# A change to a kernel

A Trainium2 kernel in raw Bass. Each change is traced through the code before it is run; then its result is given, and at the end why.

## The inputs

From the reference program:

~~~python
kernel_name = 'mk_decoder_postln_d1_seqx_r8_f72ed7'
~~~

The reference program's inputs, by name, type and shape:

~~~text
x: float32 [16, 64, 128]
ctx_1024: float32 [16, 64, 128]
L0_attn_W1: float32 [128, 384]
L0_attn_b1: float32 [384]
L0_attn_W2: float32 [128, 128]
L0_attn_b2: float32 [128]
L0_xattn_wq: float32 [128, 128]
L0_xattn_bq: float32 [128]
L0_xattn_wk: float32 [128, 128]
L0_xattn_bk: float32 [128]
L0_xattn_wv: float32 [128, 128]
L0_xattn_bv: float32 [128]
L0_xattn_wo: float32 [128, 128]
L0_xattn_bo: float32 [128]
L0_ffn_norm1_w: float32 [128]
L0_ffn_Wq: float32 [128, 128]
L0_ffn_Wk: float32 [128, 32]
L0_ffn_Wv: float32 [128, 32]
L0_ffn_Wo: float32 [128, 128]
L0_ffn_norm2_w: float32 [128]
L0_ffn_router_w: float32 [128, 8]
L0_ffn_router_b: float32 [8]
L0_ffn_W1: float32 [8, 128, 512]
L0_ffn_b1: float32 [8, 512]
L0_ffn_W2: float32 [8, 128, 512]
L0_ffn_b2: float32 [8, 512]
L0_ffn_W3: float32 [8, 512, 128]
L0_ffn_b3: float32 [8, 128]
~~~

## The kernel

This version passes the check below. Parts that the changes do not touch are left out, as marked.

~~~python
from contextlib import ExitStack
import numpy as np
import concourse.bass as bass
from concourse import mybir
F32 = mybir.dt.float32
BF16 = mybir.dt.bfloat16
I32 = mybir.dt.int32
ALU = mybir.AluOpType
ACT = mybir.ActivationFunctionType
AX = mybir.AxisListType
P = 128
D = 128
S = 64
B = 16
NT = B * S // P
HD = 8
NP = 8
FF = 512
NE = 8
SCALE = float(HD) ** -0.5
STAGES = 3
STEPS = STAGES * NT
RT_EXP = 12
LN_EPS = 1e-5
RMS_EPS = 1e-6
NG = 26
NJ = 24
C_ID = 0
C_I2 = C_ID + P
C_MASK = C_I2 + S
C_COS = C_MASK + 512
C_SIN = C_COS + D
C_MA = C_SIN + D
C_M8 = C_MA + 2
C_IOTA = C_M8 + NP
C_TRI = C_IOTA + P
C_J = C_TRI + P
C_K = C_J + NG
C_LT = C_K + NE
C_P = C_LT + NE * NE
C_T = C_P + 1
C_ORD = C_T + 2 * NT
C_END = C_ORD + NE
def decoder_kernel(nc, t_in, consts, out):
    ctx = ExitStack()
    with ctx:
        def sb(name, shape, dt=F32):
            return ctx.enter_context(nc.sbuf_tensor(name, shape, dt))
        def sem(name):
            return ctx.enter_context(nc.semaphore(name))
        bank = [ctx.enter_context(nc.psum_tensor(f"bank{i}", [P, 512], F32)) for i in range(8)]
        ps_score = [bank[0], bank[1]]
        ps_pt = [bank[2], bank[3]]
        ps_xt, ps_qkv, ps_o, ps_y = bank[4], bank[5], bank[6], bank[7]
        ps_v = ps_xt[:, 2 * P:3 * P]
        cst = sb("cst", [P, C_END])
        ident = cst[:, C_ID:C_ID + P]
        fold2 = cst[:, C_I2:C_I2 + S]
        mask_a = cst[:, C_MA:C_MA + 2]
        mask_p = cst[:, C_M8:C_M8 + NP]
        ident_bf = sb("ident_bf", [P, P], BF16)
        mask_bf = sb("mask_bf", [P, 512], BF16)
# ... lines 63 to 71 left out
        wx_raw = sb("wx_raw", [P, 4, D])
        wkv_raw = sb("wkv_raw", [P, 2, 32])
        w_q = sb("w_q", [P, 3, D])
        w_k = sb("w_k", [P, 3, D])
        w_v = sb("w_v", [P, 3, D])
        w_o = sb("w_o", [P, 3, D])
        bias_col = sb("bias_col", [P, 3, 3])
        bias_qa = sb("bias_qa", [P, 3, 2])
        bias_row = sb("bias_row", [P, 2, D])
        w_norm = sb("w_norm", [P, 2, D])
        rope_c = sb("rope_c", [P, D])
        rope_s = sb("rope_s", [P, D])
        xt = sb("xt", [P, 2, 2, P])
        q2 = sb("q2", [P, 3, 2, 2, S])
        kt = sb("kt", [P, 2, P])
        k2 = sb("k2", [P, 3, 2, NP, S])
        vbd = sb("vbd", [P, 4, 2, 4, 2, 17])
        s_sb = sb("s_sb", [P, 2, 512])
        p_sb = sb("p_sb", [P, 2, 512])
        pt_sb = sb("pt_sb", [P, 2, 512])
        smax = sb("smax", [P, 2, NP])
        rsum = sb("rsum", [P, 2, 2 * NP])
        o_sb = sb("o_sb", [P, 2, 2, NP, 2, HD])
        ot_sb = sb("ot_sb", [P, 2, P])
        res = sb("res", [P, 2, D])
        stats = sb("stats", [P, 2, 6])
        mv = sb("mv", [P, 2, 2])
        rstd = sb("rstd", [P, 2, 4])
        half_neg = sb("half_neg", [P, 1])
        all_in = sb("all_in", [P, 1])
        rope_a = sb("rope_a", [P, D])
        rope_b = sb("rope_b", [P, D])
        sq = sb("sq", [P, D])
        w1 = sb("w1", [P, NE, FF])
        w2 = sb("w2", [P, NE, FF])
        w3 = sb("w3", [P, NE, 4, D])
        rw = sb("rw", [P, NE])
        rb = sb("rb", [P, NE])
        b_raw = sb("b_raw", [NE, 2 * FF + D])
        b_hi = sb("b_hi", [NE, 2 * FF + D], BF16)
        b_mid = sb("b_mid", [NE, 2 * FF + D], BF16)
        b_lo = sb("b_lo", [NE, 2 * FF + D], BF16)
        b_row = sb("b_row", [3, NE, 2 * FF + D], BF16)
        xm = sb("xm", [P, NT, D])
        xmt = sb("xmt", [P, NT, D])
        logit = sb("logit", [P, NT, NE])
        rt = sb("rt", [P, 8, NT, NE])
        rv = sb("rv", [P, 8, NT])
        sel = sb("sel", [P, NT, NE], BF16)
        tri_bf = sb("tri_bf", [P, P], BF16)
        iota_bf = sb("iota_bf", [P, P], BF16)
        all1_bf = sb("all1_bf", [P, P], BF16)
        over = sb("over", [P, NE, NE])
        n_tiles = sb("n_tiles", [P, NE])
        first = sb("first", [P, NE])
        ex_f = sb("ex_f", [1, NJ, NE])
# ... lines 128 to 130 left out
        last_i = sb("last_i", [1, 2], I32)
        dest = sb("dest", [P, NT, NE])
        slot_f = sb("slot_f", [P, 2, NT])
        slot_i = sb("slot_i", [P, 2, NT], I32)
        part_i = sb("part_i", [P, 2, 2 * NT], I32)
        part_f = sb("part_f", [P, 2, 2 * NT])
        lo_hot = sb("lo_hot", [P, 2 * NT, P], BF16)
        hi_hot = sb("hi_hot", [P, 2 * NT, NG])
        hi_p = sb("hi_p", [P, 2 * NT, NG], BF16)
        hi_t = sb("hi_t", [P, 2 * NT, NG], BF16)
        tok_i = sb("tok_i", [P, NG], I32)
        xs = sb("xs", [P, 2, P])
        xgt = sb("xgt", [P, 2, P])
# ... lines 144 to 168 left out
        c_bqa = sem("c_bqa")
        c_rope = sem("c_rope")
        c_resb = sem("c_resb")
        c_bparts = sem("c_bparts")
        c_half = sem("c_half")
        c_hot = sem("c_hot")
        pe_wx = sem("pe_wx")
# ... lines 176 to 212 left out
        d_rt = sem("d_rt")
        a_rt = sem("a_rt")
        pe_rank = sem("pe_rank")
        pe_tok = sem("pe_tok")
        d_sel = sem("d_sel")
        d_ex = sem("d_ex")
        d_xs = sem("d_xs")
        d_hot = sem("d_hot")
        d_tok = sem("d_tok")
        xm_out = sem("xm_out")
        y_zero = sem("y_zero")
        y_out_s = sem("y_out_s")
        g_all = sem("g_all")
        g_gather = sem("g_gather")
# ... lines 227 to 238 left out
        xm_d = nc.dram_tensor("xm_scratch", (NT * P, D), F32, kind="Internal").ap()
        y_d = nc.dram_tensor("y_scratch", (NJ * P, D), F32, kind="Internal").ap()
        block = ctx.enter_context(nc.Block())
        def rstd_sum(n):
            return mv[:, n % 2, 0:1]
        def cnt_rs(n):
            return n + 1 if n < NT else (NT + 2 * (n - NT + 1) if n < 2 * NT else 3 * NT + (n - 2 * NT + 1))
        @block.sync
        def _(sp):
# ... lines 248 to 250 left out
            sp.dma_start(w_o[:, 0, :], t_in["L0_attn_W2"]).then_inc(in_w, 16)
            b1 = t_in["L0_attn_b1"].rearrange("(h c d) -> c h d", c=3, d=HD)
            for c in range(3):
                sp.dma_start(bias_col[:, 0, c:c + 1], b1[c].rearrange("h (d u) -> h d u", u=1)).then_inc(in_b, 16)
            for c, n in enumerate(("bq", "bk", "bv")):
                sp.dma_start(bias_col[:, 1, c:c + 1],
                             t_in["L0_xattn_" + n].rearrange("(d u) -> d u", u=1)).then_inc(in_b, 16)
# ... lines 258 to 264 left out
            sp.dma_start(rb[:, :], t_in["L0_ffn_router_b"].rearrange("(a e) -> a e", a=1)
                         .to_broadcast([P, NE])).then_inc(in_moe, 16)
            sp.wait_ge(c_bparts, 5)
            for k, part in enumerate((b_hi, b_mid, b_lo)):
                sp.dma_start(b_row[k:k + 1, :, :], part[:, :]).then_inc(in_brow, 16)
            sp.wait_ge(c_zero, 7)
            sp.dma_start(y_d.rearrange("(a q) e -> q a e", q=P), eo[:, :, :]).then_inc(y_zero, 16)
# ... lines 272 to 274 left out
            sp.wait_ge(y_zero, 16)
            sp.wait_ge(d_ex, 1)
            last = sp.value_load(last_i[0:1, 0:1], min_val=NT - 1, max_val=NJ // 2 - 1)
            with sp.Fori(0, last + 1) as i:
                sp.wait_ge(d_eo, 2 * i + 2)
                sp.dma_start(y_d.rearrange("(a q) e -> q a e", q=P)[:, bass.ds(i * 2, 2), :],
                             eo[:, bass.ds(i * 2, 2), :]).then_inc(y_out_s, 16)
            for t in range(NT):
                sp.wait_ge(d_fin, t + 1)
                sp.dma_start(out.rearrange(tiles, c=2)[:, t, :], y_out[:, t, :]).then_inc(out_done, 16)
            sp.wait_ge(out_done, 16 * NT)
        MOE_LOADS = 16 * (2 + NE + 2)
        @block.gpsimd
        def _(pool):
            g = nc.gpsimd
            g.memset(half_neg[:, :], -0.5).then_inc(c_half, 1)
            pool.wait_ge(in_cst, 16)
            pool.wait_ge(in_w, 32)
            wv = w_raw[:, :].rearrange("e (h c d) -> e c h d", c=3, d=HD)
            for c, w in enumerate((w_q, w_k, w_v)):
                g.tensor_copy(w[:, 0, :].rearrange("e (h d) -> e h d", d=HD), wv[:, c]).then_inc(c_wq, 1)
            pool.wait_ge(in_b, 96)
            pool.wait_ge(c_zero, 6)
            for s in range(3):
                for a in range(2):
                    g.tensor_tensor(bias_qa[:, s, a:a + 1], bias_col[:, s, 0:1], mask_a[:, a:a + 1],
                                    ALU.mult).then_inc(c_bqa, 1)
            def first_residual():
                pool.wait_ge(in_x, 16)
                pool.wait_ge(in_w3rd, 16 * 11)
                g.tensor_tensor(res_b[:, 0, :, :], x_tok[:, :, :],
                                bias_row[:, 0:1, :].to_broadcast([P, NT, D]), ALU.add).then_inc(c_resb, 1)
            def late_setup():
                g.tensor_tensor(rope_c[:, :], cst[:, C_COS:C_COS + D], w_norm[:, 0, :], ALU.mult).then_inc(c_rope, 1)
                g.tensor_tensor(rope_s[:, :], cst[:, C_SIN:C_SIN + D], w_norm[:, 0, :], ALU.mult).then_inc(c_rope, 1)
                for i, w in enumerate((w_k, w_v)):
                    g.tensor_copy(w[:, 2, :].rearrange("e (g r d) -> e g r d", r=4, d=HD),
                                  wkv_raw[:, i, :].rearrange("e (g u d) -> e g u d", u=1, d=HD)
                                  .to_broadcast([P, 4, 4, HD])).then_inc(c_wq, 1)
                g.tensor_copy(b_hi[:, :], b_raw[:, :]).then_inc(c_bparts, 1)
                pool.wait_ge(c_bparts, 1)
                g.tensor_tensor(b_raw[:, :], b_raw[:, :], b_hi[:, :], ALU.subtract).then_inc(c_bparts, 1)
                pool.wait_ge(c_bparts, 2)
                g.tensor_copy(b_mid[:, :], b_raw[:, :]).then_inc(c_bparts, 1)
                pool.wait_ge(c_bparts, 3)
                g.tensor_tensor(b_raw[:, :], b_raw[:, :], b_mid[:, :], ALU.subtract).then_inc(c_bparts, 1)
                pool.wait_ge(c_bparts, 4)
                g.tensor_copy(b_lo[:, :], b_raw[:, :]).then_inc(c_bparts, 1)
            def expand_keys(n):
                pool.wait_ge(a_k, n + 1)
                if n >= 3:
                    pool.wait_ge(pe_s, 2 * (n - 2))
                g.tensor_tensor(
                    k2[:, n % 3, :, :, :],
                    kt[:, n % 2, :].rearrange("c (b u k) -> c b u k", b=2, u=1).to_broadcast([P, 2, NP, S]),
                    mask_p.rearrange("c (v p u) -> c v p u", v=1, u=1).to_broadcast([P, 2, NP, S]),
                    ALU.mult).then_inc(g_k2, 1)
            links = [0]
            def link():
                links[0] += 1
                pool.wait_ge(g_rq, links[0])
            def row_scale(n):
                s, i = n // NT, n % 2
                r = rstd[:, i, :]
                if s < 2:
                    pool.wait_ge(d_mv, n + 1)
                    if n >= 2:
                        pool.wait_ge(d_x, n - 1)
                        if n - 2 >= NT:
                            pool.wait_ge(d_ra, 2 * (n - 2 - NT + 1))
                    g.tensor_scalar(r[:, 0:1], mv[:, i, 1:2], LN_EPS, None, ALU.add).then_inc(g_rq, 1)
                    link()
                    g.tensor_tensor(r[:, 1:2], r[:, 0:1], half_neg[:, :], ALU.pow).then_inc(g_rs, 1)
                    if s == 1:
                        pool.wait_ge(g_rs, cnt_rs(n) - 1)
                        g.tensor_tensor(r[:, 2:3], r[:, 1:2], r[:, 1:2], ALU.mult).then_inc(g_rq, 1)
                        link()
                        g.tensor_tensor(r[:, 2:3], r[:, 2:3], mv[:, i, 1:2], ALU.mult).then_inc(g_rq, 1)
                        link()
                        g.tensor_scalar(r[:, 2:3], r[:, 2:3], RMS_EPS, None, ALU.add).then_inc(g_rq, 1)
                        link()
                        g.tensor_tensor(r[:, 3:4], r[:, 2:3], half_neg[:, :], ALU.pow).then_inc(g_rs, 1)
                else:
                    pool.wait_ge(a_sq, n - 2 * NT + 1)
                    pool.wait_ge(d_ra, 2 * NT)
                    if n - 2 >= 2 * NT:
                        pool.wait_ge(d_xm, n - 2 - 2 * NT + 1)
                    g.tensor_scalar(r[:, 0:1], rstd_sum(n), 1.0 / D, RMS_EPS, ALU.mult, ALU.add).then_inc(g_rq, 1)
                    link()
                    g.tensor_tensor(r[:, 1:2], r[:, 0:1], half_neg[:, :], ALU.pow).then_inc(g_rs, 1)
            def add_bias(n):
                if n < NT:
                    pool.wait_ge(d_x, n + 1)
                    g.tensor_tensor(res_b[:, 1, n, :], x1[:, n, :], bias_row[:, 1, :], ALU.add).then_inc(c_resb, 1)
            def last_scale(t):
                pool.wait_ge(d_fmv, t + 1)
                g.tensor_scalar(frstd[:, t, 0:1], fmv[:, t, 1:2], LN_EPS, None, ALU.add).then_inc(g_frs, 1)
                pool.wait_ge(g_frs, 2 * t + 1)
                g.tensor_tensor(frstd[:, t, 1:2], frstd[:, t, 0:1], half_neg[:, :], ALU.pow).then_inc(g_frs, 1)
            expand_keys(0)
            expand_keys(1)
            first_residual()
            for it in range(STEPS + 3):
                if it >= 3:
                    row_scale(it - 3)
                if it + 2 < STEPS:
                    expand_keys(it + 2)
                if it >= 4:
                    add_bias(it - 4)
                if it == 3:
                    late_setup()
            for t in range(NT):
                pool.wait_ge(d_res, 2 * NT + t + 1)
                g.tensor_tensor(base[:, t, :], h3[:, t, :], x2[:, t, :], ALU.add).then_inc(c_base, 1)
            pool.wait_ge(xm_out, 16 * NT)
            pool.wait_ge(d_tok, 1)
            for j in range(NG):
                pool.indirect_dma_start(xg[:, j, :], None, xm_d[:, :],
                                        bass.IndirectOffsetOnAxis(ap=tok_i[:, j:j + 1], axis=0)).then_inc(g_gather, 16)
                if j % 2 == 1:
                    pool.wait_ge(g_gather, 16 * (j + 1))
            last = pool.value_load(last_i[0:1, 0:1], min_val=NT - 1, max_val=NJ // 2 - 1)
            pool.wait_ge(y_out_s, last * 16 + 16)
            g.tensor_tensor(all_in[:, :], half_neg[:, :], half_neg[:, :], ALU.mult).then_inc(g_all, 1)
            pool.wait_ge(g_all, 1)
            for t in range(NT):
                for k in range(2):
                    pool.indirect_dma_start(yg[:, 2 * t + k, :], None, y_d[:, :],
                                            bass.IndirectOffsetOnAxis(ap=slot_i[:, k, t:t + 1], axis=0)).then_inc(g_yg[t], 16)
                if t >= 2:
                    last_scale(t - 2)
            last_scale(NT - 2)
            last_scale(NT - 1)
        @block.tensor
        def _(pe):
            mm = nc.tensor.matmul
            def turn(o, i, idn):
                return mm(o, i, idn, start=True, stop=True, is_transpose=True)
            def turn_x(n):
                s, t = n // NT, n % NT
                if s == 0:
                    pe.wait_ge(in_x, 16)
                elif s == 1:
                    pe.wait_ge(d_x, t + 1)
                    pe.wait_ge(in_ctx, 16)
                else:
                    pe.wait_ge(d_xr, 2 * (t + 1))
                if n >= 1:
# ... lines 423 to 429 left out
            def project(n):
# ... lines 431 to 440 left out
                if n == 2 * NT:
                    pe.wait_ge(c_wq, 5)
                kv = xt[:, i, 1 if s == 1 else 0, :]
                mm(ps_qkv[:, 0:P], w_q[:, s, :], xt[:, i, 0, :], start=True, stop=True)
                mm(ps_qkv[:, P:2 * P], w_k[:, s, :], kv, start=True, stop=True)
                mm(ps_v, kv, w_v[:, s, :], start=True, stop=True).then_inc(pe_qkv, 1)
            def scores(n, b):
                m, i = 2 * n + b, n % 3
                if b == 0:
                    pe.wait_ge(a_q, 2 * (n + 1))
                    pe.wait_ge(g_k2, n + 1)
                if m >= 2:
                    pe.wait_ge(d_s, m - 1)
                mm(ps_score[b][:, :], ident_bf[:, :], mask_bf[:, :], start=True, stop=False)
                mm(ps_score[b][:, :], q2[:, i, b, :, :].rearrange("c a q -> c (a q)"),
                   k2[:, i, b, :, :].rearrange("c p k -> c (p k)"), start=False, stop=True).then_inc(pe_s, 1)
            def turn_p(n, b):
                m = 2 * n + b
                pe.wait_ge(a_p, m + 1)
                if m >= 2:
                    pe.wait_ge(a_pt, m - 1)
                for j in range(4):
                    k = turn(ps_pt[b][:, j * P:(j + 1) * P], p_sb[:, b, j * P:(j + 1) * P], ident)
                k.then_inc(pe_pt, 1)
            def values(n, b):
                m, i = 2 * n + b, n % 4
                pe.wait_ge(a_pt, m + 1)
                if b == 0:
                    pe.wait_ge(d_v, 4 * (n + 1))
                    if n >= 1:
                        pe.wait_ge(d_o, 2 * n)
                for j in range(4):
                    c = b * 136 + j * 34
                    k = mm(ps_o[:, c:c + 34], pt_sb[:, b, j * P:(j + 1) * P],
                           vbd[:, i, b, j, :, :].rearrange("k p c -> k (p c)"), start=True, stop=True)
                k.then_inc(pe_o, 1)
            def turn_o(n):
                i = n % 2
                pe.wait_ge(d_o, 2 * (n + 1))
                if n >= 1:
                    pe.wait_ge(d_res, n)
                for b in range(2):
                    k = mm(ps_y[:, b * S:(b + 1) * S], o_sb[:, i, b, :, :, :].rearrange("q p a d -> q (p a d)"),
                           fold2, start=True, stop=True)
                k.then_inc(pe_ot, 1)
            def out_proj(n):
                s, i = n // NT, n % 2
                pe.wait_ge(a_ot, n + 1)
                mm(ps_y[:, P:2 * P], ot_sb[:, i, :], w_o[:, s, :], start=True, stop=True).then_inc(pe_y, 1)
            def route_turn(h):
                for t in range(4 * h, 4 * h + 4):
                    pe.wait_ge(d_xm, t + 1)
                    k = turn(ps_pt[h][:, (t % 4) * P:(t % 4 + 1) * P], xm[:, t, :], ident)
                k.then_inc(pe_rt_turn, 1)
            def route_logits(h):
                pe.wait_ge(a_rt_copy, h + 1)
                pe.wait_ge(in_moe, MOE_LOADS)
                for t in range(4 * h, 4 * h + 4):
                    k = mm(ps_qkv[:, t * NE:(t + 1) * NE], xmt[:, t, :], rw[:, :], start=True, stop=True)
                k.then_inc(pe_lg, 1)
# ... lines 501 to 533 left out
            route_logits(1)
            ps_rank, ps_count, ps_tok = bank[6][:, 0:NT * NE], bank[6][:, NT * NE:NT * NE + NE], bank[7][:, 0:NG]
            pe.wait_ge(d_sel, 1)
            pe.wait_ge(c_hot, 3)
            mm(ps_rank, tri_bf[:, :], sel[:, :, :].rearrange("q t e -> q (t e)"), start=True, stop=False)
            for t in range(NT - 1):
                u = NT - 1 - t
                mm(bank[6][:, (t + 1) * NE:NT * NE], all1_bf[:, :],
                   sel[:, t:t + 1, :].to_broadcast([P, u, NE]), start=False, stop=(t == NT - 2))
            for t in range(NT):
                k = mm(ps_count, all1_bf[:, :], sel[:, t, :], start=(t == 0), stop=(t == NT - 1))
            k.then_inc(pe_rank, 1)
            pe.wait_ge(d_hot, 2)
            for c in range(2 * NT):
                pe.wait_ge(d_hot, 3 + c)
                mm(ps_tok, lo_hot[:, c, :], hi_p[:, c, :], start=(c == 0), stop=False)
                k = mm(ps_tok, lo_hot[:, c, :], hi_t[:, c, :], start=False, stop=(c == 2 * NT - 1))
            k.then_inc(pe_tok, 1)
            ps_h1, ps_h2 = [bank[0], bank[2]], [bank[1], bank[3]]
            ps_ht, ps_e, ps_xgt = bank[4], [bank[5], bank[6]], bank[7]
            def turn_slots():
                for u in range(2):
                    k = turn(ps_xgt[:, u * P:(u + 1) * P], xs[:, u, :], ident)
                k.then_inc(pe_xgt, 1)
            def up(u, e):
                for dst, w, c in ((ps_h1, w1, 0), (ps_h2, w2, FF)):
                    mm(dst[u][:, :], xgt[:, u, :], w[:, bass.ds(e, 1), :].rearrange("d a f -> d (a f)"),
                       start=True, stop=False)
                    mm(dst[u][:, :], ones_bf[:, :],
                       b_row[:, bass.ds(e, 1), c:c + FF].rearrange("d a f -> d (a f)"),
                       start=False, stop=True).then_inc(pe_h, 1)
            def turn_h(u):
                for c in range(4):
                    k = turn(ps_ht[:, c * P:(c + 1) * P], hh[:, u, c * P:(c + 1) * P], ident)
                k.then_inc(pe_ht, 1)
            def down(u, e):
                dst = ps_e[u][:, 0:D]
                for c in range(4):
                    mm(dst, ht[:, u, c * P:(c + 1) * P], w3[:, bass.ds(e, 1), c, :].rearrange("d a f -> d (a f)"),
                       start=(c == 0), stop=False)
                mm(dst, ones_bf[:, :], b_row[:, bass.ds(e, 1), 2 * FF:2 * FF + D].rearrange("d a f -> d (a f)"),
                   start=False, stop=True).then_inc(pe_e, 1)
            def experts_of(i):
                w = pe.value_load(quad_i[0:1, bass.ds(i, 1)], min_val=0, max_val=NE ** 4 - 1)
                return tuple(pe.snap((w >> 3 * k) & 7) for k in range(4))
            pe.wait_ge(in_brow, 48)
            pe.wait_ge(in_moe, MOE_LOADS)
            pe.wait_ge(d_ex, 1)
            pe.wait_ge(d_tok, 1)
            ea, eb, _, _ = experts_of(0)
            last = pe.value_load(last_i[0:1, 0:1], min_val=NT - 1, max_val=NJ // 2 - 1)
# ... lines 585 to 617 left out
        def _(act):
            A = nc.scalar.activation
            act.dma_start(cst[:, :], consts).then_inc(in_cst, 16)
            for c, n in enumerate(("wq", "wk", "wv", "wo")):
                act.dma_start(wx_raw[:, c, :], t_in["L0_xattn_" + n]).then_inc(in_wx, 16)
            for r, n in ((bias_row[:, 0, :], "L0_attn_b2"), (bias_row[:, 1, :], "L0_xattn_bo"),
                         (w_norm[:, 0, :], "L0_ffn_norm1_w"), (w_norm[:, 1, :], "L0_ffn_norm2_w")):
                act.dma_start(r, t_in[n].rearrange("(a e) -> a e", a=1).to_broadcast([P, D])).then_inc(in_w3rd, 16)
            act.dma_start(w_q[:, 2, :], t_in["L0_ffn_Wq"]).then_inc(in_w3rd, 16)
            act.dma_start(w_o[:, 2, :], t_in["L0_ffn_Wo"]).then_inc(in_w3rd, 16)
            act.dma_start(wkv_raw[:, 0, :], t_in["L0_ffn_Wk"]).then_inc(in_w3rd, 16)
            act.dma_start(wkv_raw[:, 1, :], t_in["L0_ffn_Wv"]).then_inc(in_w3rd, 16)
            act.dma_start(b_raw[:, 0:FF], t_in["L0_ffn_b1"]).then_inc(in_w3rd, 16)
            act.dma_start(b_raw[:, FF:2 * FF], t_in["L0_ffn_b2"]).then_inc(in_w3rd, 16)
            act.dma_start(b_raw[:, 2 * FF:], t_in["L0_ffn_b3"]).then_inc(in_w3rd, 16)
            def copy_xt(n):
                act.wait_ge(pe_xt, n + 1)
                if n >= 2:
                    act.wait_ge(pe_qkv, n - 1)
                w = 2 if n // NT == 1 else 1
                A(xt[:, n % 2, 0:w, :].rearrange("c x t -> c (x t)"), ps_xt[:, 0:w * P], ACT.Copy).then_inc(a_xt, 1)
            def copy_qk(n):
# ... lines 640 to 651 left out
            def exponent(n, b):
                m = 2 * n + b
                act.wait_ge(d_s, m + 1)
                if m >= 2:
                    act.wait_ge(pe_pt, m - 1)
                A(p_sb[:, b, :], s_sb[:, b, :], ACT.Exp, scale=SCALE).then_inc(a_p, 1)
            def copy_pt(n, b):
                m = 2 * n + b
                act.wait_ge(pe_pt, m + 1)
                if m >= 2:
                    act.wait_ge(pe_o, m - 1)
                A(pt_sb[:, b, :], ps_pt[b][:, :], ACT.Copy).then_inc(a_pt, 1)
            def copy_ot(n):
                s = n // NT
                act.wait_ge(pe_ot, n + 1)
                if n >= 2:
                    act.wait_ge(pe_y, n - 1)
                A(ot_sb[:, n % 2, :], ps_y[:, 0:P], ACT.Identity, bias=bias_col[:, s, 2:3]).then_inc(a_ot, 1)
            def square(n):
                t = n - 2 * NT
                act.wait_ge(d_res, n + 1)
                if t >= 1:
                    act.wait_ge(a_sq, t)
                if t >= 2:
                    act.wait_ge(g_rs, cnt_rs(n - 2))
                A(sq[:, :], h3[:, t, :], ACT.Square, accum_out=mv[:, n % 2, 0:1]).then_inc(a_sq, 1)
# ... lines 678 to 680 left out
            act.wait_ge(pe_wx, 1)
            for c, w in enumerate((w_q, w_k, w_v, w_o)):
                k = A(w[:, 1, :], ps_pt[0][:, c * P:(c + 1) * P], ACT.Copy)
            k.then_inc(a_wx, 1)
            copy_xt(1)
            copy_qk(1)
            for it in range(STEPS + 3):
                if it - 3 >= 2 * NT:
                    square(it - 3)
                if it + 2 < STEPS:
                    copy_xt(it + 2)
                if it < STEPS:
                    exponent(it, 0)
                if 1 <= it <= STEPS:
                    copy_pt(it - 1, 0)
                    copy_pt(it - 1, 1)
                if it < STEPS:
                    exponent(it, 1)
                if 2 <= it < STEPS + 2:
                    copy_ot(it - 2)
                if it + 2 < STEPS:
                    copy_qk(it + 2)
            for h in range(2):
                act.wait_ge(pe_rt_turn, h + 1)
                A(xmt[:, 4 * h:4 * h + 4, :].rearrange("c t q -> c (t q)"), ps_pt[h][:, :], ACT.Copy).then_inc(a_rt_copy, 1)
            act.wait_ge(d_rt, RT_EXP)
            A(rv[:, 3, :], rv[:, 2, :], ACT.Exp).then_inc(a_rt, 1)
            ps_h1 = [bank[0], bank[2]]
            def copy_slots(u):
                A(xgt[:, u, :], bank[7][:, u * P:(u + 1) * P], ACT.Copy).then_inc(a_xgt, 1)
            def gate(u):
                A(silu[:, u, :], ps_h1[u][:, :], ACT.Silu).then_inc(a_silu, 1)
            def copy_ht(u):
                A(ht[:, u, :], bank[4][:, :], ACT.Copy).then_inc(a_ht, 1)
            act.wait_ge(pe_xgt, 1)
            copy_slots(0)
            copy_slots(1)
            act.wait_ge(pe_h, 1)
            gate(0)
            act.wait_ge(pe_xgt, 2)
            act.wait_ge(pe_h, 2)
            copy_slots(0)
            act.wait_ge(pe_h, 3)
            gate(1)
            act.wait_ge(pe_h, 4)
            copy_slots(1)
            act.wait_ge(pe_ht, 1)
            copy_ht(0)
            act.wait_ge(d_ex, 1)
            last = act.value_load(last_i[0:1, 0:1], min_val=NT - 1, max_val=NJ // 2 - 1)
            with act.Fori(0, last) as i:
                act.wait_ge(pe_h, 4 * i + 5)
                act.wait_ge(d_hh, 2 * i + 1)
                gate(0)
# ... lines 735 to 748 left out
        def _(dve):
            v = nc.vector
            def row_max(n, b):
                m = 2 * n + b
                dve.wait_ge(pe_s, m + 1)
                if m >= 2:
                    dve.wait_ge(d_s, m - 1)
                v.tensor_reduce(smax[:, b, :], ps_score[b][:, :].rearrange("q (p k) -> q p k", k=S),
                                AX.X, ALU.max).then_inc(d_mx, 1)
            def minus_max(n, b):
                m = 2 * n + b
                dve.wait_ge(d_mx, m + 1)
                if m >= 2:
                    dve.wait_ge(a_p, m - 1)
                v.tensor_tensor(s_sb[:, b, :].rearrange("q (p k) -> q p k", k=S),
                                ps_score[b][:, :].rearrange("q (p k) -> q p k", k=S),
                                smax[:, b, :].rearrange("q (p u) -> q p u", u=1).to_broadcast([P, NP, S]),
                                ALU.subtract).then_inc(d_s, 1)
            def copy_v(n):
                i = n % 4
                dve.wait_ge(pe_qkv, n + 1)
                if n == 0:
                    dve.wait_ge(c_zero, 6)
                if n >= 4:
                    dve.wait_ge(pe_o, 2 * (n - 3))
                for b in range(2):
                    for p2 in range(2):
                        v.tensor_copy(vbd[p2 * S:(p2 + 1) * S, i, b, :, p2, 0:16],
                                      ps_v[b * S:(b + 1) * S, :]
                                      .rearrange("k (j p c) -> k j p c", p=2, c=16)[:, :, p2, :]).then_inc(d_v, 1)
            def norm_o(n):
# ... lines 780 to 783 left out
                o = ps_o[:, 0:272].rearrange("q (b p c) -> q b p c", b=2, c=17)
                v.reciprocal(rsum[:, i, :].rearrange("q (b p u) -> q b p u", b=2, u=1),
                             o[:, :, :, 16:17]).then_inc(d_rs, 1)
                dve.wait_ge(d_rs, n + 1)
                if n >= 2:
                    dve.wait_ge(pe_ot, n - 1)
                for a in range(2):
                    q = slice(a * S, (a + 1) * S)
                    v.tensor_tensor(o_sb[q, i, :, :, a, :], o[q, :, :, a * HD:(a + 1) * HD],
                                    rsum[q, i, :].rearrange("q (b p u) -> q b p u", b=2, u=1)
                                    .to_broadcast([S, 2, NP, HD]), ALU.mult).then_inc(d_o, 1)
            def add_res(n):
                s, t, i = n // NT, n % NT, n % 2
                dve.wait_ge(pe_y, n + 1)
                if s < 2:
                    dve.wait_ge(c_resb, 1 if s == 0 else t + 2)
                    if n >= 2:
                        dve.wait_ge(d_x, n - 1)
                    v.tensor_tensor(res[:, i, :], ps_y[:, P:2 * P], res_b[:, s, t, :], ALU.add).then_inc(d_res, 1)
                    dve.wait_ge(d_res, n + 1)
                    v.bn_stats(stats[:, i, :], res[:, i, :]).then_inc(d_st, 1)
# ... lines 805 to 807 left out
                    v.bn_aggr(mv[:, i, :], stats[:, i, :]).then_inc(d_mv, 1)
                else:
                    dve.wait_ge(d_x, NT + t + 1)
                    v.tensor_tensor(h3[:, t, :], ps_y[:, P:2 * P], x2[:, t, :], ALU.add).then_inc(d_res, 1)
            def finish(n):
                s, t, i = n // NT, n % NT, n % 2
                dve.wait_ge(g_rs, cnt_rs(n))
                if s < 2:
                    v.tensor_scalar((x1, x2)[s][:, t, :], res[:, i, :], mv[:, i, 0:1], rstd[:, i, 1:2],
                                    ALU.subtract, ALU.mult).then_inc(d_x, 1)
                if s == 1:
                    dve.wait_ge(d_x, n + 1)
                    if t == 0:
                        dve.wait_ge(c_rope, 2)
                    if t >= 1:
                        dve.wait_ge(d_xr, 2 * t)
                    for r, w in ((rope_a, rope_c), (rope_b, rope_s)):
                        v.scalar_tensor_tensor(r[:, :], x2[:, t, :], rstd[:, i, 3:4], w[:, :],
                                               ALU.mult, ALU.mult).then_inc(d_ra, 1)
                    dve.wait_ge(d_ra, 2 * (t + 1))
                    ra = rope_a[:, :].rearrange("q (h e) -> q h e", e=2)
                    rbb = rope_b[:, :].rearrange("q (h e) -> q h e", e=2)
                    half = D // 2
                    v.tensor_tensor(xr[:, t, 0:half], ra[:, :, 0], rbb[:, :, 1], ALU.subtract).then_inc(d_xr, 1)
                    v.tensor_tensor(xr[:, t, half:D], rbb[:, :, 0], ra[:, :, 1], ALU.add).then_inc(d_xr, 1)
                if s == 2:
                    v.scalar_tensor_tensor(xm[:, t, :], h3[:, t, :], rstd[:, i, 1:2], w_norm[:, 1, :],
                                           ALU.mult, ALU.mult).then_inc(d_xm, 1)
            v.memset(vbd[:, :, :, :, :, :], 0.0).then_inc(c_zero, 1)
            v.memset(o_sb[:, :, :, :, :, :], 0.0).then_inc(c_zero, 1)
# ... lines 838 to 845 left out
            v.tensor_copy(ident_bf[:, :], ident).then_inc(c_bf, 1)
            v.tensor_copy(mask_bf[:, :], cst[:, C_MASK:C_MASK + 512]).then_inc(c_bf, 1)
            v.tensor_copy(tri_bf[:, :], cst[:, C_TRI:C_TRI + P]).then_inc(c_hot, 1)
            v.tensor_copy(iota_bf[:, :], cst[:, C_IOTA:C_IOTA + P]).then_inc(c_hot, 1)
            copy_v(0)
            copy_v(1)
# ... lines 852 to 866 left out
            def link(ins):
                chain[0] += 1
                ins.then_inc(d_rt, 1)
                dve.wait_ge(d_rt, chain[0])
            dve.wait_ge(pe_lg, 2)
            full = [P, NT, NE]
            lg = logit[:, :, :]
            def bc(ap):
                return ap.rearrange("q (t u) -> q t u", u=1).to_broadcast(full)
            dve.wait_ge(in_moe, MOE_LOADS)
            v.tensor_tensor(lg, ps_qkv[:, 0:NT * NE].rearrange("q (t e) -> q t e", e=NE), rb[:, :].rearrange("q (u e) -> q u e", u=1).to_broadcast(full),
                            ALU.add).then_inc(d_lg, 1)
            dve.wait_ge(d_lg, 1)
            order = cst[:, C_ORD:C_ORD + NE].rearrange("q (u e) -> q u e", u=1).to_broadcast(full)
            def pick(src, vmax, one_hot):
                link(v.tensor_reduce(vmax, src, AX.X, ALU.max))
                link(v.tensor_tensor(rt[:, 0, :, :], src, bc(vmax), ALU.is_equal))
                link(v.tensor_tensor(rt[:, 1, :, :], rt[:, 0, :, :], order, ALU.mult))
                link(v.tensor_reduce(rv[:, 7, :], rt[:, 1, :, :], AX.X, ALU.max))
                link(v.tensor_tensor(one_hot, rt[:, 1, :, :], bc(rv[:, 7, :]), ALU.is_equal))
            pick(lg, rv[:, 0, :], rt[:, 2, :, :])
            link(v.scalar_tensor_tensor(rt[:, 3, :, :], rt[:, 2, :, :], -3.0e38, lg, ALU.mult, ALU.add))
            pick(rt[:, 3, :, :], rv[:, 1, :], rt[:, 4, :, :])
            link(v.tensor_tensor(rv[:, 2, :], rv[:, 1, :], rv[:, 0, :], ALU.subtract))
            assert chain[0] == RT_EXP, chain
            v.tensor_tensor(sel[:, :, :], rt[:, 2, :, :], rt[:, 4, :, :], ALU.add).then_inc(d_sel, 1)
            dve.wait_ge(a_rt, 1)
            link(v.tensor_scalar(rv[:, 4, :], rv[:, 3, :], 1.0, None, ALU.add))
            link(v.reciprocal(rv[:, 5, :], rv[:, 4, :]))
            link(v.tensor_tensor(rv[:, 6, :], rv[:, 3, :], rv[:, 5, :], ALU.mult))
            dve.wait_ge(pe_rank, 1)
            sq8 = [P, NE, NE]
            def rows(c, n):
                return cst[:, c:c + n].rearrange("q (u e) -> q u e", u=1)
            link(v.tensor_tensor(over[:, :, :],
                                 bank[6][:, NT * NE:NT * NE + NE].rearrange("q (e u) -> q e u", u=1).to_broadcast(sq8),
                                 rows(C_K, NE).to_broadcast(sq8), ALU.is_gt))
            link(v.tensor_reduce(n_tiles[:, :], over[:, :, :], AX.X, ALU.add))
            link(v.tensor_tensor(over[:, :, :], rows(C_LT, NE * NE).rearrange("q u (e f) -> q (u e) f", f=NE),
                                 n_tiles[:, :].rearrange("q (u e) -> q u e", u=1).to_broadcast(sq8), ALU.mult))
            link(v.tensor_reduce(first[:, :], over[:, :, :], AX.X, ALU.add))
            link(v.scalar_tensor_tensor(dest[:, :, :], first[:, :].rearrange("q (u e) -> q u e", u=1).to_broadcast(full),
                                        float(P), bank[6][:, 0:NT * NE].rearrange("q (t e) -> q t e", e=NE),
                                        ALU.mult, ALU.add))
            for k in range(2):
                link(v.tensor_tensor(rt[:, k, :, :], rt[:, 2 + 2 * k, :, :], dest[:, :, :], ALU.mult))
                link(v.tensor_reduce(slot_f[:, k, :], rt[:, k, :, :], AX.X, ALU.add))
            sf = slot_f[:, :, :].rearrange("q k t -> q (k t)")
            si = slot_i[:, :, :].rearrange("q k t -> q (k t)")
            link(v.tensor_copy(si, sf))
            link(v.tensor_scalar(part_i[:, 0, :], si, P - 1, None, ALU.bitwise_and))
            link(v.tensor_scalar(part_i[:, 1, :], si, 7, None, ALU.logical_shift_right))
            link(v.tensor_copy(part_f[:, :, :], part_i[:, :, :]))
            hot = [P, 2 * NT, NG]
            link(v.tensor_tensor(hi_hot[:, :, :], rows(C_J, NG).to_broadcast(hot),
                                 part_f[:, 1, :].rearrange("q (c u) -> q c u", u=1).to_broadcast(hot), ALU.is_equal))
            v.tensor_scalar(hi_p[:, :, :], hi_hot[:, :, :], cst[:, C_P:C_P + 1], None, ALU.mult).then_inc(d_hot, 1)
            v.tensor_tensor(hi_t[:, :, :], hi_hot[:, :, :],
                            cst[:, C_T:C_T + 2 * NT].rearrange("q (c u) -> q c u", u=1).to_broadcast(hot),
                            ALU.mult).then_inc(d_hot, 1)
            dve.wait_ge(c_hot, 3)
            for c in range(2 * NT):
                v.tensor_scalar(lo_hot[:, c, :], iota_bf[:, :], part_f[:, 0, c:c + 1], None,
                                ALU.is_equal).then_inc(d_hot, 1)
            ex = [1, NJ, NE]
            link(v.tensor_tensor(ex_f[:, :, :], first[0:1, :].rearrange("q (u e) -> q u e", u=1).to_broadcast(ex),
                                 cst[0:1, C_J:C_J + NJ].rearrange("q (j u) -> q j u", u=1).to_broadcast(ex), ALU.is_le))
            link(v.tensor_reduce(ex_n[:, :], ex_f[:, :, :], AX.X, ALU.add))
            link(v.tensor_scalar(ex_n[:, :], ex_n[:, :], -1.0, None, ALU.add))
            ex_pair = ex_n[:, :].rearrange("o (i u) -> o i u", u=2)
            link(v.scalar_tensor_tensor(quad_f[:, 0, :], ex_pair[:, :, 1], float(NE), ex_pair[:, :, 0],
                                        ALU.mult, ALU.add))
            link(v.scalar_tensor_tensor(quad_f[:, 1, 0:NJ // 2 - 1], quad_f[:, 0, 1:NJ // 2], float(NE * NE),
                                        quad_f[:, 0, 0:NJ // 2 - 1], ALU.mult, ALU.add))
            link(v.tensor_copy(quad_i[:, 0:NJ // 2 - 1], quad_f[:, 1, 0:NJ // 2 - 1]))
            link(v.scalar_tensor_tensor(last_i[:, 1:2], first[0:1, NE - 1:NE], -1.0, n_tiles[0:1, NE - 1:NE],
                                        ALU.add, ALU.add))
            v.tensor_scalar(last_i[:, 0:1], last_i[:, 1:2], 1, None, ALU.logical_shift_right).then_inc(d_ex, 1)
            dve.wait_ge(pe_tok, 1)
            v.tensor_copy(tok_i[:, :], bank[7][:, 0:NG]).then_inc(d_tok, 1)
            ps_h2, ps_e = [bank[1], bank[3]], [bank[5], bank[6]]
            def take_slots(j):
                v.tensor_scalar(xs[:, :, :], xg[:, bass.ds(j, 2), :], 0.0, None, ALU.add).then_inc(d_xs, 1)
            def hidden(u):
                v.tensor_tensor(hh[:, u, :], ps_h2[u][:, :], silu[:, u, :], ALU.mult).then_inc(d_hh, 1)
            def keep_out(u, j):
                v.tensor_scalar(eo[:, bass.ds(j, 1), :].rearrange("q a e -> q (a e)"), ps_e[u][:, 0:D],
                                0.0, None, ALU.add).then_inc(d_eo, 1)
            dve.wait_ge(g_gather, 32)
            take_slots(0)
            dve.wait_ge(g_gather, 64)
            dve.wait_ge(pe_xgt, 1)
            take_slots(2)
            for u in range(2):
                dve.wait_ge(a_silu, u + 1)
                dve.wait_ge(pe_h, 2 * u + 2)
                hidden(u)
            dve.wait_ge(y_zero, 16)
            dve.wait_ge(d_ex, 1)
            last = dve.value_load(last_i[0:1, 0:1], min_val=NT - 1, max_val=NJ // 2 - 1)
            with dve.Fori(0, last) as i:
                dve.wait_ge(g_gather, 32 * i + 96)
                dve.wait_ge(pe_xgt, i + 2)
                take_slots(2 * i + 4)
                dve.wait_ge(a_silu, 2 * i + 3)
                dve.wait_ge(pe_h, 4 * i + 6)
# ... lines 973 to 986 left out
            def step(ins):
                fin[0] += 1
                ins.then_inc(d_st, 1)
                dve.wait_ge(d_st, fin[0])
            def normalise(t):
                dve.wait_ge(g_frs, 2 * (t + 1))
                v.tensor_scalar(y_out[:, t, :], acc[:, t, :], fmv[:, t, 0:1], frstd[:, t, 1:2],
                                ALU.subtract, ALU.mult).then_inc(d_fin, 1)
            dve.wait_ge(c_base, NT)
            for t in range(NT):
                dve.wait_ge(g_yg[t], 32)
                step(v.scalar_tensor_tensor(acc[:, t, :], yg[:, 2 * t, :], rv[:, 5, t:t + 1], base[:, t, :],
                                            ALU.mult, ALU.add))
                step(v.scalar_tensor_tensor(acc[:, t, :], yg[:, 2 * t + 1, :], rv[:, 6, t:t + 1], acc[:, t, :],
                                            ALU.mult, ALU.add))
                step(v.bn_stats(fstats[:, t, :], acc[:, t, :]))
                v.bn_aggr(fmv[:, t, :], fstats[:, t, :]).then_inc(d_fmv, 1)
# ... lines 1004 to 1006 left out
def _consts():
# ... lines 1008 to 1010 left out
    c[r, C_I2 + r % S] = 1
    q, k = r[:, None] % S, np.arange(512)[None, :] % S
    c[:, C_MASK:C_MASK + 512] = np.where(k <= q, 0.0, -1e30)
    half = P // 2
    theta = (np.float32(1.0) / np.float32(10000.0) ** (np.arange(half, dtype=np.float32) / np.float32(half)))
    ang = (r % S).astype(np.float32)[:, None] * theta[None, :].astype(np.float32)
    c[:, C_COS:C_COS + P] = np.repeat(np.cos(ang), 2, axis=1)
    c[:, C_SIN:C_SIN + P] = np.repeat(np.sin(ang), 2, axis=1)
    c[r, C_MA + (r // HD) % 2] = 1
    c[r, C_M8 + r // (2 * HD)] = 1
    c[:, C_IOTA:C_IOTA + P] = r
    c[:, C_TRI:C_TRI + P] = r[:, None] < r[None, :]
    c[:, C_J:C_J + NG] = np.arange(NG)
    c[:, C_K:C_K + NE] = P * np.arange(NE)
    e = np.arange(NE)
    c[:, C_LT:C_LT + NE * NE] = (e[None, :] < e[:, None]).ravel()
    c[:, C_P] = r
    c[:, C_T:C_T + 2 * NT] = P * (np.arange(2 * NT) % NT)
    c[:, C_ORD:C_ORD + NE] = NE - e
    return c
def kernel(**inputs):
# ... lines 1032 to 1035 left out
    for name, a in inputs.items():
        a = np.ascontiguousarray(a)
        arrays["in_" + name] = a
        t_in[name] = nc.dram_tensor("in_" + name, a.shape, mybir.dt.from_np(a.dtype), kind="ExternalInput").ap()
    arrays["in_consts"] = _consts()
    consts = nc.dram_tensor("in_consts", (P, C_END), F32, kind="ExternalInput").ap()
    out = nc.dram_tensor("out", (B, S, D), F32, kind="ExternalOutput").ap()
# ... lines 1043 to 1046 left out
~~~

## The check

Each version is built for the chip and then run in the instruction-level simulator with its race detector on. The run must end, and the outputs must be finite and agree with the reference within bounds. A version can fail by a data race, a semaphore race, a deadlock, NaN or inf, wrong values, a read of memory that it has not written, or a refusal by the build. The simulator fills memory that was never written with NaN and refuses most reads of bytes that still belong to an earlier tile.

## Change 1, to the kernel above

~~~diff
--- before.py
+++ after.py
@@ -98,6 +98,7 @@
         mv = sb("mv", [P, 2, 2])
         rstd = sb("rstd", [P, 2, 4])
         half_neg = sb("half_neg", [P, 1])
+        silu_first = sb("silu_first", [P, 1])
         all_in = sb("all_in", [P, 1])
         rope_a = sb("rope_a", [P, D])
         rope_b = sb("rope_b", [P, D])
@@ -304,22 +305,22 @@
                 pool.wait_ge(in_w3rd, 16 * 11)
                 g.tensor_tensor(res_b[:, 0, :, :], x_tok[:, :, :],
                                 bias_row[:, 0:1, :].to_broadcast([P, NT, D]), ALU.add).then_inc(c_resb, 1)
-            def late_setup():
-                g.tensor_tensor(rope_c[:, :], cst[:, C_COS:C_COS + D], w_norm[:, 0, :], ALU.mult).then_inc(c_rope, 1)
-                g.tensor_tensor(rope_s[:, :], cst[:, C_SIN:C_SIN + D], w_norm[:, 0, :], ALU.mult).then_inc(c_rope, 1)
-                for i, w in enumerate((w_k, w_v)):
-                    g.tensor_copy(w[:, 2, :].rearrange("e (g r d) -> e g r d", r=4, d=HD),
-                                  wkv_raw[:, i, :].rearrange("e (g u d) -> e g u d", u=1, d=HD)
+            def late_setup(i):
+                if i < 2:
+                    r, c = ((rope_c, C_COS), (rope_s, C_SIN))[i]
+                    g.tensor_tensor(r[:, :], cst[:, c:c + D], w_norm[:, 0, :], ALU.mult).then_inc(c_rope, 1)
+                elif i < 4:
+                    g.tensor_copy((w_k, w_v)[i - 2][:, 2, :].rearrange("e (g r d) -> e g r d", r=4, d=HD),
+                                  wkv_raw[:, i - 2, :].rearrange("e (g u d) -> e g u d", u=1, d=HD)
                                   .to_broadcast([P, 4, 4, HD])).then_inc(c_wq, 1)
-                g.tensor_copy(b_hi[:, :], b_raw[:, :]).then_inc(c_bparts, 1)
-                pool.wait_ge(c_bparts, 1)
-                g.tensor_tensor(b_raw[:, :], b_raw[:, :], b_hi[:, :], ALU.subtract).then_inc(c_bparts, 1)
-                pool.wait_ge(c_bparts, 2)
-                g.tensor_copy(b_mid[:, :], b_raw[:, :]).then_inc(c_bparts, 1)
-                pool.wait_ge(c_bparts, 3)
-                g.tensor_tensor(b_raw[:, :], b_raw[:, :], b_mid[:, :], ALU.subtract).then_inc(c_bparts, 1)
-                pool.wait_ge(c_bparts, 4)
-                g.tensor_copy(b_lo[:, :], b_raw[:, :]).then_inc(c_bparts, 1)
+                else:
+                    if i > 4:
+                        pool.wait_ge(c_bparts, i - 4)
+                    part = (b_hi, b_mid, b_lo)[(i - 4) // 2]
+                    if i % 2 == 0:
+                        g.tensor_copy(part[:, :], b_raw[:, :]).then_inc(c_bparts, 1)
+                    else:
+                        g.tensor_tensor(b_raw[:, :], b_raw[:, :], part[:, :], ALU.subtract).then_inc(c_bparts, 1)
             def expand_keys(n):
                 pool.wait_ge(a_k, n + 1)
                 if n >= 3:
@@ -381,8 +382,8 @@
                     expand_keys(it + 2)
                 if it >= 4:
                     add_bias(it - 4)
-                if it == 3:
-                    late_setup()
+                if 3 <= it < 12:
+                    late_setup(it - 3)
             for t in range(NT):
                 pool.wait_ge(d_res, 2 * NT + t + 1)
                 g.tensor_tensor(base[:, t, :], h3[:, t, :], x2[:, t, :], ALU.add).then_inc(c_base, 1)
@@ -393,6 +394,7 @@
                                         bass.IndirectOffsetOnAxis(ap=tok_i[:, j:j + 1], axis=0)).then_inc(g_gather, 16)
                 if j % 2 == 1:
                     pool.wait_ge(g_gather, 16 * (j + 1))
+            pool.wait_ge(d_ex, 1)
             last = pool.value_load(last_i[0:1, 0:1], min_val=NT - 1, max_val=NJ // 2 - 1)
             pool.wait_ge(y_out_s, last * 16 + 16)
             g.tensor_tensor(all_in[:, :], half_neg[:, :], half_neg[:, :], ALU.mult).then_inc(g_all, 1)
@@ -705,6 +707,8 @@
                 A(xmt[:, 4 * h:4 * h + 4, :].rearrange("c t q -> c (t q)"), ps_pt[h][:, :], ACT.Copy).then_inc(a_rt_copy, 1)
             act.wait_ge(d_rt, RT_EXP)
             A(rv[:, 3, :], rv[:, 2, :], ACT.Exp).then_inc(a_rt, 1)
+            act.wait_ge(c_half, 1)
+            A(silu_first[:, :], half_neg[:, :], ACT.Silu)
             ps_h1 = [bank[0], bank[2]]
             def copy_slots(u):
                 A(xgt[:, u, :], bank[7][:, u * P:(u + 1) * P], ACT.Copy).then_inc(a_xgt, 1)
@@ -890,10 +894,6 @@
             link(v.tensor_tensor(rv[:, 2, :], rv[:, 1, :], rv[:, 0, :], ALU.subtract))
             assert chain[0] == RT_EXP, chain
             v.tensor_tensor(sel[:, :, :], rt[:, 2, :, :], rt[:, 4, :, :], ALU.add).then_inc(d_sel, 1)
-            dve.wait_ge(a_rt, 1)
-            link(v.tensor_scalar(rv[:, 4, :], rv[:, 3, :], 1.0, None, ALU.add))
-            link(v.reciprocal(rv[:, 5, :], rv[:, 4, :]))
-            link(v.tensor_tensor(rv[:, 6, :], rv[:, 3, :], rv[:, 5, :], ALU.mult))
             dve.wait_ge(pe_rank, 1)
             sq8 = [P, NE, NE]
             def rows(c, n):
@@ -908,9 +908,10 @@
             link(v.scalar_tensor_tensor(dest[:, :, :], first[:, :].rearrange("q (u e) -> q u e", u=1).to_broadcast(full),
                                         float(P), bank[6][:, 0:NT * NE].rearrange("q (t e) -> q t e", e=NE),
                                         ALU.mult, ALU.add))
-            for k in range(2):
-                link(v.tensor_tensor(rt[:, k, :, :], rt[:, 2 + 2 * k, :, :], dest[:, :, :], ALU.mult))
-                link(v.tensor_reduce(slot_f[:, k, :], rt[:, k, :, :], AX.X, ALU.add))
+            both = [P, 2, NT, NE]
+            link(v.tensor_tensor(rt[:, 0:2, :, :], rt[:, 2:6:2, :, :],
+                                 dest[:, :, :].rearrange("q (u t) e -> q u t e", u=1).to_broadcast(both), ALU.mult))
+            link(v.tensor_reduce(slot_f[:, :, :], rt[:, 0:2, :, :], AX.X, ALU.add))
             sf = slot_f[:, :, :].rearrange("q k t -> q (k t)")
             si = slot_i[:, :, :].rearrange("q k t -> q (k t)")
             link(v.tensor_copy(si, sf))
@@ -928,6 +929,8 @@
             for c in range(2 * NT):
                 v.tensor_scalar(lo_hot[:, c, :], iota_bf[:, :], part_f[:, 0, c:c + 1], None,
                                 ALU.is_equal).then_inc(d_hot, 1)
+            dve.wait_ge(pe_tok, 1)
+            v.tensor_copy(tok_i[:, :], bank[7][:, 0:NG]).then_inc(d_tok, 1)
             ex = [1, NJ, NE]
             link(v.tensor_tensor(ex_f[:, :, :], first[0:1, :].rearrange("q (u e) -> q u e", u=1).to_broadcast(ex),
                                  cst[0:1, C_J:C_J + NJ].rearrange("q (j u) -> q j u", u=1).to_broadcast(ex), ALU.is_le))
@@ -942,8 +945,10 @@
             link(v.scalar_tensor_tensor(last_i[:, 1:2], first[0:1, NE - 1:NE], -1.0, n_tiles[0:1, NE - 1:NE],
                                         ALU.add, ALU.add))
             v.tensor_scalar(last_i[:, 0:1], last_i[:, 1:2], 1, None, ALU.logical_shift_right).then_inc(d_ex, 1)
-            dve.wait_ge(pe_tok, 1)
-            v.tensor_copy(tok_i[:, :], bank[7][:, 0:NG]).then_inc(d_tok, 1)
+            dve.wait_ge(a_rt, 1)
+            link(v.tensor_scalar(rv[:, 4, :], rv[:, 3, :], 1.0, None, ALU.add))
+            link(v.reciprocal(rv[:, 5, :], rv[:, 4, :]))
+            link(v.tensor_tensor(rv[:, 6, :], rv[:, 3, :], rv[:, 5, :], ALU.mult))
             ps_h2, ps_e = [bank[1], bank[3]], [bank[5], bank[6]]
             def take_slots(j):
                 v.tensor_scalar(xs[:, :, :], xg[:, bass.ds(j, 2), :], 0.0, None, ALU.add).then_inc(d_xs, 1)
~~~

### Trace

1. Hunks in order.
   - New SBUF `silu_first` [P,1].
   - Pool `late_setup()` becomes `late_setup(i)`; it touches `rope_c/s`, `w_k/w_v[:, 2]`, `b_hi/mid/lo`, `b_raw`, `c_rope`, `c_wq`, `c_bparts`.
   - It is called for `3 <= it < 12`.
   - Pool gains `pool.wait_ge(d_ex, 1)` before reading `last_i`.
   - ACT gains a wait on `c_half` and a Silu from `half_neg` to `silu_first`.
   - The DVE block of `a_rt` wait and `rv` 4, 5, 6 moves from after `sel` to after `d_ex`.
   - Two multiply/reduce pairs on `rt`/`slot_f` merge into one pair.
   - The `tok_i` copy from bank 7 (`pe_tok`, `d_tok`) moves ahead of the `ex_f` chain.

2. `silu_first`: growth is 4 bytes of data per partition. The full total cannot be formed, since buffers such as `xg` and `eo` are declared in lines left out. The instruction reads `half_neg`, written by `g.memset(half_neg[:, :], -0.5).then_inc(c_half, 1)`, and ACT waits for `c_half >= 1`. No printed line writes `half_neg` again. `silu_first` is written once and read nowhere. Silu is already used in `gate`, and SBUF to SBUF is legal on ScalarE. Silu(-0.5) is finite. The neighbour before it, the Exp, shares no bytes. Nothing remains open here.

3. `late_setup` counts, for `it` = 3..11, `i` = 0..8.
   - i=0: `rope_c`; i=1: `rope_s`; `c_rope` reaches 2 at it=4.
   - i=2, 3: `w_k`, `w_v` with `wkv_raw` 0 and 1; `c_wq` goes 3 to 5 at it=6.
   - i=4: part index 0, copy `b_hi`, no wait, `c_bparts` 1.
   - i=5: wait 1, index 0, subtract `b_hi`, 2.
   - i=6: wait 2, index 1, copy `b_mid`, 3.
   - i=7: wait 3, index 1, subtract `b_mid`, 4.
   - i=8: wait 4, index 2, copy `b_lo`, 5.
   The sequence of operations and waits equals the removed one. STEPS+3 = 27, so all nine trips occur. The name `c` in the rope branch is local and shadows nothing needed.

4. Are the inputs loaded? `first_residual` on Pool waits `in_w3rd` at 16*11. ACT's increments on it are 4 rows, `w_q`, `w_o`, two `wkv_raw`, three `b_raw`: 11. That is the full total, and it is met before the loop. `cst` is covered by `in_cst` 16.

5. Can the later schedule deadlock? Three consumers matter.
   - DVE `finish(8)` waits `c_rope` 2. Pool reaches it=4 after `row_scale(1)` and `expand_keys(6)`, needing `d_mv` 2, `a_k` 7 and `pe_s` 8: all from tiles before 8.
   - PE at `n == 2 * NT`, which is 16, waits `c_wq` 5. Pool at it=6 needs `row_scale(3)` and `expand_keys(8)`. The latter needs `a_k` 9 and `pe_s` 12. Tile 8's keys do not depend on tile 16.
   - SP waits `c_bparts` 5, now reached at it=11, after `row_scale(8)` (`d_mv` 9) and `expand_keys(13)`. This needs context and stage 1 inputs. Could an input they need be queued on SP behind that wait? Printed SP lines after it carry `in_brow`, `y_zero`, outputs. Lines 272 to 274 are left out; `xm_out` has no printed increment elsewhere and needs a place. The printed lines show no load for stage 1 there, so no cycle is shown. `in_brow` itself is waited for only before the experts.

6. The early removal of `dve.wait_ge(a_rt, 1)`: ACT waits `d_rt >= 12`, and DVE may now push `d_rt` past 12 before ACT looks. Can a different increment satisfy that wait wrongly? All `d_rt` increments come from DVE links, each followed by `dve.wait_ge(d_rt, chain[0])`, so the twelfth completes before the thirteenth is issued. A value of 12 or more always means `rv[:, 2]` is written. The assertion on `chain[0]` sits before the moved block and still counts 5+1+5+1 = 12.

7. With the wait gone, does DVE overwrite something ACT uses? The Exp reads `rv` 2 and writes `rv` 3. Between `sel` and the moved block DVE writes `over`, `n_tiles`, `first`, `dest`, `rt` 0 and 1, `slot_*`, `part_*`, hot tiles, `tok_i`, `ex_*`, `quad_*`, `last_i`: none in `rv`. The moved block rewaits `a_rt` 1 before reading `rv` 3, and `rv` 5 and 6 are first read in the final loop on DVE, after links that wait for their completion. Ordering holds.

8. Merged product. `rt[:, 2:6:2, :, :]` selects planes 2 and 4, shape [128, 2, 8, 8]; strides are 128, 8, 1 elements. `dest` as [128, 1, 8, 8] broadcast to [128, 2, 8, 8] has a step of 0 on the new dim. The output `rt[:, 0:2]` is 128 contiguous elements. The Trainium skill speaks of three 3-D patterns for this layout; three free dims fit, and t,e collapse besides. Output planes 0, 1 do not overlap inputs 2, 4. The reduction over X of [128, 2, 8, 8] gives [128, 2, 8], the shape of `slot_f`. For k=0 plane 2 and for k=1 plane 4, as before. Both are linked, so `sf` is complete before `si`. The unlinked `sel` add only reads planes 2 and 4, and nothing overwrites them. Values are identical.

9. `tok_i` moved up. DVE waits `pe_tok` after issuing `d_hot` 1..18; PE's largest wait is 3+15 = 18, so PE can finish. PE does not wait `d_ex` until after the `pe_tok` matmuls, so no cycle arises. Bank 7 next gets `ps_xgt`, after PE's `pe.wait_ge(d_tok, 1)`. Bank 6, written later by `down`, was last read by DVE in linked instructions before.

10. Does anyone rely on `d_tok` implying `last_i`? Pool did: it waited only `d_tok` and then loaded `last_i`. The added `pool.wait_ge(d_ex, 1)` covers it. SP, PE, ACT and DVE each wait `d_ex` 1 before their load. Pool's `slot_i` use is covered by the link on `si`, earlier than `tok_i`. `d_ex` is raised by DVE without waiting on later gathers: between `d_tok` and `d_ex` there are only linked DVE operations. Pool cannot be stuck.

11. After `d_ex` DVE waits `a_rt`. ACT reaches the Exp after `pe_rt_turn` 2 and `d_rt` 12, both earlier. The Silu then needs only `c_half`, raised by Pool's first instruction. ACT goes on to `pe_xgt`, which depends on later DVE work, in the right direction.

12. Weighing. The riskiest access is Pool's read of `last_i`, now written after `tok_i`; `pool.wait_ge(d_ex, 1)` closes it. Next is the lost `a_rt` wait, closed by its return before `rv` 4. The residual doubt lies in SP lines left out and in the builder's view of the stepped slice. The forecast is a pass.

Verdict before the run: it passes the check (chance of passing: 93 in 100).

### Result

The version passed the check.

## Why change 1 passed

A near version failed with a data race:

~~~text
RaceCondition: Single-core race (core 0)
READ(last_i) without proper synchronization with prior op WRITE(last_i) which is DVE instruction #441, but this READ is only synchronized with DVE instructions through #433.
Prior Instruction I-3993 : DVE TensorScalarPtr wait:S[d_rt]>=31 out=[dt.int32@last_i_set:[[2, 1], [1, 1]]] in=[dt.int32@last_i_set+1:[[2, 1], [1, 1]], 1] op0=AluOpType.logical_shift_right reverse0=False op1=AluOpType.bypass reverse1=False apply_transpose=False is_tensor_scalar_addr=False is_scalar_tensor_tensor=False is_tensor_tensor_scan=False negate_second_output=False  update:S[d_ex]++1
[cut]
~~~

From that version to this one:

~~~diff
--- before.py
+++ after.py
@@ -395,4 +395,5 @@
                 if j % 2 == 1:
                     pool.wait_ge(g_gather, 16 * (j + 1))
+            pool.wait_ge(d_ex, 1)
             last = pool.value_load(last_i[0:1, 0:1], min_val=NT - 1, max_val=NJ // 2 - 1)
             pool.wait_ge(y_out_s, last * 16 + 16)
~~~

The easiest place to break was Pool's read of `last_i`. In the kernel before the change, DVE raised `d_ex` when it wrote `last_i[:, 0:1]` and only afterwards copied `tok_i` and raised `d_tok`. Pool's `pool.wait_ge(d_tok, 1)` therefore also covered `last_i`, with no wait of its own. The change moves the `tok_i` copy ahead of the `ex_f` chain, so `d_tok` no longer says anything about `last_i`.

The near version lacks only `pool.wait_ge(d_ex, 1)`. Its message names the pair: the write is DVE #441, and the read is synchronized only through #433. From `ex_f` to the shift that raises `d_ex` there are eight DVE instructions, so #433 is the `tok_i` copy. The printed `wait:S[d_rt]>=31` fits the moved order: 12 links for routing, 12 through `hi_hot`, 7 through `last_i[:, 1:2]`.

The deciding rule comes from the message and the code: a wait for a semaphore's increment does not cover what its producer does only after that increment. The added wait names the increment carried by the write itself. It cannot block, since DVE goes from `d_tok` to `d_ex` without waiting on Pool.

The wait that moved down, `dve.wait_ge(a_rt, 1)`, still stands before the first read of `rv[:, 3, :]`. No run on a chip is shown.

The trace in hindsight. The forecast was right. Step 10 decided it: it asked whether anyone relied on `d_tok` implying `last_i`, found that Pool did, and named the line that the near version lacks. Step 6 also holds, because each link waits for its own count before the next is issued. One sentence of step 7 is false: `rv[:, 5, :]` is not first read in the final loop, since the link that writes `rv[:, 6, :]` in the moved block already reads it. The link on the reciprocal orders that read, so the step's conclusion stands.

Step 5 rested on left-out SP lines for the stage 1 loads; the passing run settles that no deadlock arose there. Step 2 left the SBUF total open, against its own closing sentence that nothing remains open, and step 12 left the stepped slice `rt[:, 2:6:2, :, :]` open with the builder; the pass settles both for the build and simulator.

To carry over. When an instruction that raises a semaphore is moved ahead of other writes on its engine, list every reader that used that semaphore to cover those writes, and check that each now has a wait that covers the write it needs, such as one on the increment carried by that write.
